# A change to a kernel

A Trainium2 kernel in raw Bass for eight cores. Each change is traced through the code before it is run; then its result is given, and at the end why.

## The inputs

From the reference program:

~~~python
kernel_name = 'mk_dlrm_tower_d1_rec_r8_9814b5'
~~~

The reference program's inputs, by name, type and shape, before any split over the cores:

~~~text
dense_ctx: float32 [2048, 16]
ids: int32 [2048, 40]
tbl_0: float32 [12500, 32]
tbl_1: float32 [1250, 32]
tbl_2: float32 [1000, 32]
tbl_3: float32 [12500, 32]
tbl_4: float32 [125000, 32]
tbl_5: float32 [125000, 32]
tbl_6: float32 [1000, 32]
tbl_7: float32 [125000, 32]
tbl_8: float32 [1250, 32]
tbl_9: float32 [1000, 32]
tbl_10: float32 [12500, 32]
tbl_11: float32 [1250, 32]
tbl_12: float32 [125000, 32]
tbl_13: float32 [12500, 32]
tbl_14: float32 [1250, 32]
tbl_15: float32 [1000, 32]
tbl_16: float32 [12500, 32]
tbl_17: float32 [12500, 32]
tbl_18: float32 [125000, 32]
tbl_19: float32 [12500, 32]
tbl_20: float32 [125000, 32]
tbl_21: float32 [1000, 32]
tbl_22: float32 [1000, 32]
tbl_23: float32 [1000, 32]
tbl_24: float32 [12500, 32]
tbl_25: float32 [12500, 32]
tbl_26: float32 [12500, 32]
tbl_27: float32 [1250, 32]
tbl_28: float32 [1000, 32]
tbl_29: float32 [1000, 32]
tbl_30: float32 [1000, 32]
tbl_31: float32 [12500, 32]
tbl_32: float32 [1000, 32]
tbl_33: float32 [1250, 32]
tbl_34: float32 [12500, 32]
tbl_35: float32 [1000, 32]
tbl_36: float32 [1000, 32]
tbl_37: float32 [1250, 32]
tbl_38: float32 [1000, 32]
tbl_39: float32 [12500, 32]
W_top1: float32 [796, 512]
b_top1: float32 [512]
W_top2: float32 [512, 256]
b_top2: float32 [256]
W_top3: float32 [256, 1]
L0_rec_W: float32 [780, 32, 32]
~~~

## The kernel

This version passes the check below. Lines that stand in the diff are not repeated here, as marked.

~~~python
# ... lines 1 to 3 stand in the diff
from concourse import mybir
from concourse.alu_op_type import AluOpType as ALU
F32 = mybir.dt.float32
I32 = mybir.dt.int32
ACT = mybir.ActivationFunctionType
CORES = 8
P = 128
FIELDS = 40
DIM = 32
PER = P // DIM
GROUPS = FIELDS // PER
BATCH = 2048
ROWS = BATCH // CORES
BT = ROWS // P
DENSE = 16
H1, H2 = 512, 256
M1, M2 = H1 // P, H2 // P
KIND = "HHGHGHGGGG"
HOT_AT = [n for n in range(GROUPS) if KIND[n] == "H"]
COLD_AT = [n for n in range(GROUPS) if KIND[n] == "G"]
HOT_GROUPS = len(HOT_AT)
SMALL = (2, 6, 9, 15, 21, 22, 23, 28, 29, 30, 32, 35, 36, 38, 1, 8, 11, 14, 27, 33)[:PER * HOT_GROUPS]
SMALL_ROWS = (1000,) * 14 + (1250,) * 6
HOT = len(SMALL)
GROUP_ROWS = [max(SMALL_ROWS[PER * g:PER * (g + 1)]) for g in range(HOT_GROUPS)]
LOW_BITS = [3 if rows <= 8 * P else 4 for rows in GROUP_ROWS]
LOW = [1 << bits for bits in LOW_BITS]
HIGH = [-(-rows // low) for rows, low in zip(GROUP_ROWS, LOW)]
PARTS = [low * DIM // P for low in LOW]
TABLE_COLS = [PER * low * DIM for low in LOW]
TABLE_AT = [sum(TABLE_COLS[:g]) for g in range(HOT_GROUPS + 1)]
COLD = tuple(f for f in range(FIELDS) if f not in SMALL)
ORDER = [0] * FIELDS
for _i, _n in enumerate(HOT_AT):
    ORDER[PER * _n:PER * (_n + 1)] = SMALL[PER * _i:PER * (_i + 1)]
for _i, _n in enumerate(COLD_AT):
    ORDER[PER * _n:PER * (_n + 1)] = COLD[PER * _i:PER * (_i + 1)]
DIAGONAL = (((0, (1, 2)), (2, (3,)), (3, (0,))), ((1, (2, 3)),))
TILES = 4
# ... lines 43 to 58 stand in the diff
UNITS = len(UNIT_LIST)
TWO_BLOCKS = 2 * P // (TILES * PER)
LAST = UNITS // TWO_BLOCKS * TWO_BLOCKS
ZBLOCKS = 2 * (UNITS // TWO_BLOCKS) + 1
SELS = P // (4 * PER)
assert UNITS - LAST == 2
def z_place(u, j):
    if u >= LAST:
        return ZBLOCKS - 1, DIM * j + PER * (u - LAST)
    r = u % TWO_BLOCKS
    return 2 * (u // TWO_BLOCKS) + j % 2, DIM * (2 * (r % 2) + j // 2) + PER * (r // 2)
FIRST_COL = []
_cols = 0
for _u in UNIT_LIST:
    if _u[0] == "quad":
        FIRST_COL.append(_cols if _u[2] == 0 else FIRST_COL[-1])
        _cols += 2 * P if _u[2] == 1 else 0
    else:
        FIRST_COL.append(_cols)
        _cols += TILES * P
W_COLS = _cols
PIECES = 3
def end_col(u):
    return FIRST_COL[u] + (2 if UNIT_LIST[u][0] == "quad" else TILES) * P
def tile_pairs(u):
    unit, out = UNIT_LIST[u], []
    for j in range(TILES):
        i, k = divmod(j, 2)
        if unit[0] == "quad":
            n, h = unit[1][k]
            q = 2 * unit[2] + i
            out.append((FIRST_COL[u] + P * k, [(q, PER * n + q, h, range(PER))]))
        elif unit[0] == "half":
            n, h = unit[1]
            out.append((FIRST_COL[u] + P * j, [(j, PER * n + j, h, range(PER))]))
        else:
            n = unit[1] + i
            out.append((FIRST_COL[u] + P * j, [(q, PER * n + q, n, places) for q, places in DIAGONAL[k]]))
    return out
def last_group(u):
    unit = UNIT_LIST[u]
    if unit[0] == "quad":
        return max(n for n, _ in unit[1])
    return unit[1][0] if unit[0] == "half" else unit[1] + 1
PIECE_ENDS = []
for _p in range(PIECES):
    _want = W_COLS * (_p + 1) // PIECES
    PIECE_ENDS.append(min((end_col(u) for u in range(UNITS) if end_col(u) >= _want), default=W_COLS))
PIECE_ENDS[-1] = W_COLS
PIECE_OF = [min(p for p in range(PIECES) if PIECE_ENDS[p] >= end_col(u)) for u in range(UNITS)]
T_RING = 3
# ... lines 110 to 188 stand in the diff
DRAINS = [x for x in ORDERED if x[0] in ("drain_hot", "drain_units")]
DRAIN_OF = {}
for _i, _x in enumerate(DRAINS):
    if _x[0] == "drain_hot":
        DRAIN_OF[PRODUCT_OF["hot", _x[2], _x[3]]] = _i
    else:
        DRAIN_OF[PRODUCT_OF["unit", _x[1]]] = DRAIN_OF[PRODUCT_OF["unit", _x[1] + 1]] = _i
DRAIN_OF_UNITS = {x[1]: i for i, x in enumerate(DRAINS) if x[0] == "drain_units"}
DRAIN_NUMBER = {x[1:]: i for i, x in enumerate(DRAINS)}
ZOUTS = [x[1] for x in ORDERED if x[0] == "zout"]
# ... lines 199 to 204 stand in the diff
        def sb(name, shape, dt=F32):
            return ctx.enter_context(nc.sbuf_tensor(name, shape, dt))
        def ps(name, shape):
            return ctx.enter_context(nc.psum_tensor(name, shape, F32))
        def sem(name):
            return ctx.enter_context(nc.semaphore(name))
        idx = sb("idx", [P, BT, FIELDS], I32)
        low = sb("low", [P, HOT_GROUPS, PER * ROWS], I32)
        high = sb("high", [P, PER * ROWS], I32)
        one_hots = sb("one_hots", [P, 2, PER, ROWS])
        consts_sb = sb("consts_sb", [P, CONSTS])
        table = sb("table", [P, TABLE_AT[-1]])
        gathered = sb("gathered", [P, len(COLD_AT), BT, P])
        emb = sb("emb", [P, GROUPS, ROWS])
        w_sb = sb("w_sb", [P, W_COLS])
        prod = sb("prod", [P, PROD_RING, TILES, ROWS])
        z = sb("z", [P, ZBLOCKS, ROWS])
        dense_sb = sb("dense_sb", [DENSE, ROWS + H1])
        dense, w1_dense = dense_sb[:, 0:ROWS], dense_sb[:, ROWS:]
        middle_sb = sb("middle_sb", [P, len(LATE), ROWS])
        w1_sb = sb("w1_sb", [P, ZBLOCKS, H1])
        w2_sb = sb("w2_sb", [P, M1, H2])
        h1 = sb("h1", [P, M1, ROWS])
        h2 = sb("h2", [P, M2, ROWS])
        y = sb("y_sb", [1, ROWS])
        blank = sb("blank", [P, ROWS])
        blank2 = sb("blank2", [P, 1])
        pause = sb("pause", [P, PAUSE])
        ident = consts_sb[:, IDENT:IDENT + P]
        sel = consts_sb[:, SEL:SEL + SELS * DIM].rearrange("p (r m) -> p r m", r=SELS)
        fold = consts_sb[:, FOLD:FOLD + DIM]
        row_number = consts_sb[:, ROW:ROW + 1]
        low_number = consts_sb[:, LOWS:LOWS + max(PARTS)]
        b1_sb = consts_sb[:, B1:B1 + M1]
        b2_sb = consts_sb[:, B2:B2 + M2]
        w3_sb = consts_sb[:, W3:W3 + M2]
        t_ps = ps("t_ps", [P, T_RING, TILES, ROWS])
        h1_ps = ps("h1_ps", [P, M1 - len(LATE), ROWS])
        z_ps = ps("z_ps", [P, 2, ROWS])
        idx_loaded = sem("idx_loaded")
        hot_loaded = [sem(f"hot_loaded{g}") for g in range(HOT_GROUPS)]
        consts_loaded = sem("consts_loaded")
        table_loaded = [sem(f"table_loaded{g}") for g in range(HOT_GROUPS)]
        dense_loaded = sem("dense_loaded")
        w_loaded = [sem(f"w_loaded{p}") for p in range(PIECES)]
        w1_loaded = sem("w1_loaded")
        w2_loaded = sem("w2_loaded")
        gather_done = [sem(f"gather_done{i}") for i in range(len(COLD_AT))]
        paused = sem("paused")
        blank_ready = sem("blank_ready")
        low_ready = sem("low_ready")
        high_ready = sem("high_ready")
        hot_ready = sem("hot_ready")
        t_ready = sem("t_ready")
        p_ready = sem("p_ready")
        drained = sem("drained")
        turned = sem("turned")
        emb_ready = sem("emb_ready")
        z_out = sem("z_out")
        middle_ready = sem("middle_ready")
        middle_out = sem("middle_out")
        h1_ready = sem("h1_ready")
        late_ready = sem("late_ready")
        b1_ready = sem("b1_ready")
        a1_ready = sem("a1_ready")
        h2_ready = sem("h2_ready")
        a2_ready = sem("a2_ready")
        y_ready = sem("y_ready")
        y_copied = sem("y_copied")
        y_stored = sem("y_stored")
        block = ctx.enter_context(nc.Block())
        @block.sync
        def _(sp):
            def load_hot(g):
                own = slice(TABLE_AT[g], TABLE_AT[g + 1])
                sp.dma_start(low[:, g, :], hot_ids[g:g + 1, :].broadcast_to([P, PER * ROWS])).then_inc(hot_loaded[g], 16)
                if g == 0:
                    sp.dma_start(consts_sb[:, :], consts).then_inc(consts_loaded, 16)
                sp.dma_start(table[0:HIGH[g], own], hot_tables[0:HIGH[g], own]).then_inc(table_loaded[g], 16)
            def load_weights(p):
                first = PIECE_ENDS[p - 1] if p else 0
                sp.dma_start(w_sb[:, first:PIECE_ENDS[p]], weights[:, first:PIECE_ENDS[p]]).then_inc(w_loaded[p], 16)
            sp.dma_start(idx[:, :, :], ids).then_inc(idx_loaded, 16)
            load_hot(0)
            load_hot(1)
            load_weights(0)
            for g in range(2, HOT_GROUPS):
                load_hot(g)
            load_weights(1)
            sp.dma_start(dense_sb[:, :], dense_w).then_inc(dense_loaded, 16)
            sp.dma_start(w1_sb[:, :, :], w1).then_inc(w1_loaded, 16)
            load_weights(2)
            sp.dma_start(w2_sb[:, :, :], w2).then_inc(w2_loaded, 16)
        @block.gpsimd
        def _(pool):
            pool.wait_ge(idx_loaded, 16)
            for i, n in enumerate(COLD_AT):
                for q in range(PER):
                    k = PER * n + q
                    for t in range(BT):
                        nc.gpsimd.indirect_dma_start(
                            gathered[:, i, t, DIM * q:DIM * (q + 1)], None, tables[ORDER[k]],
                            bass.IndirectOffsetOnAxis(ap=idx[:, t, k:k + 1], axis=0),
                        ).then_inc(gather_done[i], 16)
                        before = BT * (PER * i + q) + t
                        if before:
                            pool.wait_ge(paused, before)
                        nc.gpsimd.memset(pause[:, :], 0.0).then_inc(paused, 1)
        @block.tensor
        def _(pe):
            def warm():
                pe.wait_ge(blank_ready, 1)
                for _ in range(WARM):
                    nc.tensor.matmul(z_ps[:, 0, :], blank[:, 0:P], blank[:, :], start=True, stop=True)
            def slot_free(s):
                if s < T_RING:
                    return
                what = SLOTS[s - T_RING]
                if what[0] == "turn":
                    pe.wait_ge(emb_ready, what[1] + 1)
                elif what[0] == "middle":
                    pe.wait_ge(middle_out, 1)
                else:
                    pe.wait_ge(p_ready, PRODUCT_OF[what] + 1)
            def fill_hot(s):
                _, g, part = SLOTS[s]
                slot_free(s)
                if part == 0:
                    pe.wait_ge(table_loaded[g], 16)
                    pe.wait_ge(hot_ready, g + 1)
                for q in range(PER):
                    col = TABLE_AT[g] + LOW[g] * DIM * q + P * part
                    last = nc.tensor.matmul(t_ps[:, s % T_RING, q, :], table[0:HIGH[g], col:col + P],
                                            one_hots[0:HIGH[g], g % 2, q, :], start=True, stop=True)
                last.then_inc(t_ready, 1)
            def drain_hot(s, g, part):
                i = PRODUCT_OF["hot", g, part]
                if part == 0:
                    slot_free(s)
                if (g, part) == (0, 0):
                    pe.wait_ge(consts_loaded, 16)
                pe.wait_ge(p_ready, i + 1)
                for q in range(PER):
                    last = nc.tensor.matmul(t_ps[DIM * q:DIM * (q + 1), s % T_RING, 0, :], fold,
                                            prod[:, i % PROD_RING, q, :], start=(part == 0), stop=(part == PARTS[g] - 1))
                last.then_inc(drained, 1)
            def turn(s, n):
                i = COLD_AT.index(n)
                slot_free(s)
                pe.wait_ge(gather_done[i], 16 * PER * BT)
# ... lines 355 to 391 stand in the diff
                    pe.wait_ge(z_out, u // TWO_BLOCKS)
                pe.wait_ge(p_ready, i[1] + 1)
                if u < LAST:
                    r = u % TWO_BLOCKS // 2
                    for c in range(4):
                        last = nc.tensor.matmul(z_ps[DIM * c:DIM * (c + 1), :, :], sel[:, r, :],
                                                prod[:, i[c // 2] % PROD_RING, 2 * (c % 2):2 * (c % 2) + 2, :],
                                                start=(r == 0), stop=(r == SELS - 1))
                else:
                    for r in range(2):
                        for j in range(TILES):
# ... lines 403 to 455 stand in the diff
                    last = nc.tensor.matmul(t_ps[0:1, s3 % T_RING, 0, :], w3_sb[:, k:k + 1], h2[:, k, :],
                                            start=(k == 0), stop=(k == M2 - 1))
                last.then_inc(y_ready, 1)
            for step, *a in ORDERED:
                if step == "warm":
                    warm()
                elif step == "fill_hot":
                    fill_hot(*a)
                elif step == "drain_hot":
# ... lines 465 to 482 stand in the diff
        def _(act):
            def emb_out(s, n):
                done = nc.scalar.copy(emb[:, n, :], t_ps[:, s % T_RING, 0, :])
                if KIND[n] == "H":
                    done._wait_ge(drained, DRAIN_NUMBER[s, HOT_AT.index(n), PARTS[HOT_AT.index(n)] - 1] + 1)
                else:
                    done._wait_ge(turned, COLD_AT.index(n) + 1)
                done.then_inc(emb_ready, 1)
            def zout(blocks):
                u = TWO_BLOCKS * (blocks[0] // 2 + 1) - 2 if len(blocks) == 2 else LAST
                n = len(blocks)
# ... lines 494 to 507 stand in the diff
                                                bias=b2_sb[:, m:m + 1])
                    done._wait_ge(h2_ready, m + 1)
                    done.then_inc(a2_ready, 1)
                done = nc.scalar.copy(y[0:1, :], t_ps[0:1, s3 % T_RING, 0, :])
                done._wait_ge(y_ready, 1)
                done.then_inc(y_copied, 1)
                act.wait_ge(y_copied, 1)
                act.dma_start(out, y[0:1, :]).then_inc(y_stored, 16)
            act.wait_ge(blank_ready, 1)
            nc.scalar.activation(blank2[:, :], blank[:, 0:1], ACT.Relu)
            act.wait_ge(consts_loaded, 16)
            for step, *a in ORDERED:
                if step == "out":
# ... lines 521 to 528 stand in the diff
        @block.vector
        def _(dve):
            def one_hot(g):
                if g >= 1:
                    dve.wait_ge(hot_ready, g)
                dve.wait_ge(hot_loaded[g], 16)
                nc.vector.tensor_scalar(high[:, :], low[:, g, :], LOW_BITS[g], None,
                                        ALU.logical_shift_right).then_inc(high_ready, 1)
                dve.wait_ge(high_ready, g + 1)
                nc.vector.tensor_scalar(low[:, g, :], low[:, g, :], LOW[g] - 1, None,
                                        ALU.bitwise_and).then_inc(low_ready, 1)
                if g == 0:
                    dve.wait_ge(consts_loaded, 16)
                if g >= 2:
                    dve.wait_ge(t_ready, PRODUCT_OF["hot", g - 2, PARTS[g - 2] - 1] + 1)
                nc.vector.tensor_scalar(one_hots[0:HIGH[g], g % 2, :, :].rearrange("p q b -> p (q b)"),
                                        high[0:HIGH[g], :], row_number[0:HIGH[g]], None, ALU.is_equal).then_inc(hot_ready, 1)
            def product(i):
                what, s = PRODUCTS[i], PRODUCT_SLOT[i]
                if what[0] == "hot":
                    done = product_hot(i, s, *what[1:])
                else:
                    done = product_unit(i, s, what[1])
                done._wait_ge(t_ready, i + 1)
                done.then_inc(p_ready, 1)
            def product_hot(i, s, g, part):
                if part == 0:
                    dve.wait_ge(low_ready, g + 1)
                return nc.vector.scalar_tensor_tensor(prod[:, i % PROD_RING, :, :].rearrange("p q b -> p (q b)"), low[:, g, :],
                                                      low_number[:, part:part + 1],
                                                      t_ps[:, s % T_RING, :, :].rearrange("p q b -> p (q b)"),
                                                      ALU.is_equal, ALU.mult)
            def product_unit(i, s, u):
                unit = UNIT_LIST[u]
                result, first = (x.rearrange("p (i k) b -> p i k b", i=2) for x in
                                 (prod[:, i % PROD_RING, :, :], t_ps[:, s % T_RING, :, :]))
                if unit[0] == "quad":
                    h, g = (x[1] for x in unit[1])
                    second = emb[:, h:g + 1:max(g - h, 1), :].unsqueeze(1)
                elif unit[0] == "half":
                    second = emb[:, unit[1][1]:unit[1][1] + 1, :].unsqueeze(1)
                else:
                    second = emb[:, unit[1]:unit[1] + 2, :].unsqueeze(2)
                return nc.vector.tensor_tensor(result, first, second.broadcast_to([P, 2, 2, ROWS]), ALU.mult)
            def layer1_out(s):
# ... lines 574 to 580 stand in the diff
                if step == "one_hot":
# ... lines 582 to 594 stand in the diff
ROW = FOLD + DIM
LOWS = ROW + 1
B1 = LOWS + max(PARTS)
B2 = B1 + M1
W3 = B2 + M2
CONSTS = W3 + M2 + 3
def pair_number(i, j):
    return i * FIELDS - i * (i + 1) // 2 + (j - i - 1)
def pair_of(first, second):
    return pair_number(min(first, second), max(first, second)), first > second
def build(shapes):
    nc = bass.Bass("TRN2", target_bir_lowering=False)
    aps = {k: nc.dram_tensor(k, shape, mybir.dt.from_np(dtype), kind="ExternalInput").ap()
           for k, (shape, dtype) in shapes.items()}
    out = nc.dram_tensor("y", (1, ROWS), F32, kind="ExternalOutput").ap()
    tower(nc, aps["ids"], aps["hot_ids"], aps["consts"], aps["hot_tables"], aps["dense_w"],
          {f: aps[f"tbl_{f}"] for f in COLD}, aps["weights"], aps["w1"], aps["w2"], out)
    return nc
def kernel(**inputs):
    from concourse.bass_utils import run_bass_kernel_spmd
    a = {k: np.asarray(v) for k, v in inputs.items()}
    pairs = a["L0_rec_W"]
    turned = pairs.transpose(0, 2, 1)
    weights = np.zeros((PER, DIM, W_COLS // DIM, DIM), np.float32)
    w1 = np.zeros((P, ZBLOCKS, H1), np.float32)
    for u in range(UNITS):
        for j, (col, fields) in enumerate(tile_pairs(u)):
            block, row = z_place(u, j)
            for q, field, h, places in fields:
                for p in places:
                    k, is_turned = pair_of(ORDER[field], ORDER[PER * h + p])
                    weights[q, :, col // DIM + p, :] = turned[k] if is_turned else pairs[k]
                    w1[row + p, block] = a["W_top1"][k]
    consts = np.zeros((P, CONSTS), np.float32)
    consts[np.arange(P), IDENT + np.arange(P)] = 1.0
    for r in range(SELS):
        for p in range(PER):
            consts[DIM * p:DIM * (p + 1), SEL + DIM * r + PER * r + p] = 1.0
    consts[np.arange(P), FOLD + np.arange(P) % DIM] = 1.0
    consts[:, ROW] = np.arange(P)
    for part in range(max(PARTS)):
        consts[:, LOWS + part] = P // DIM * part + np.arange(P) // DIM
    consts[:, B1:B1 + M1] = a["b_top1"].reshape(M1, P).T
    consts[:, B2:B2 + M2] = a["b_top2"].reshape(M2, P).T
    consts[:, W3:W3 + M2] = a["W_top3"].reshape(M2, P).T
    hot_tables = np.zeros((P, TABLE_AT[-1]), np.float32)
    for i, f in enumerate(SMALL):
        g, q = divmod(i, PER)
        rows = np.zeros((HIGH[g] * LOW[g], DIM), np.float32)
        rows[:SMALL_ROWS[i]] = a[f"tbl_{f}"]
        col = TABLE_AT[g] + LOW[g] * DIM * q
        hot_tables[:HIGH[g], col:col + LOW[g] * DIM] = rows.reshape(HIGH[g], LOW[g] * DIM)
    shared = {
        "weights": weights.reshape(P, W_COLS),
        "w1": w1,
        "consts": consts,
        "hot_tables": hot_tables,
        "w2": np.ascontiguousarray(a["W_top2"].reshape(M1, P, H2).transpose(1, 0, 2)),
    }
    for f in COLD:
        shared[f"tbl_{f}"] = np.ascontiguousarray(a[f"tbl_{f}"])
    ids = a["ids"][:, list(ORDER)].reshape(CORES, BT, P, FIELDS).transpose(0, 2, 1, 3)
    hot_ids = a["ids"][:, list(SMALL)].reshape(CORES, ROWS, HOT_GROUPS, PER).transpose(0, 2, 3, 1)
    hot_ids = hot_ids.reshape(CORES, HOT_GROUPS, PER * ROWS)
    dense_t = a["dense_ctx"].reshape(CORES, ROWS, DENSE).transpose(0, 2, 1)
    dense_w = [np.concatenate([dense_t[c], a["W_top1"][-DENSE:]], axis=1) for c in range(CORES)]
    maps = [{**shared, "ids": np.ascontiguousarray(ids[c]), "hot_ids": np.ascontiguousarray(hot_ids[c]),
             "dense_w": np.ascontiguousarray(dense_w[c])}
            for c in range(CORES)]
    nc = build({k: (v.shape, v.dtype) for k, v in maps[0].items()})
    r = run_bass_kernel_spmd(nc, maps, core_ids=list(range(CORES)))
    return np.concatenate([r.results[c]["y"].reshape(ROWS, 1) for c in range(CORES)])
~~~

## The check

Each version is built for the chip and then run in the instruction-level simulator with its race detector on. The run must end, and the outputs must be finite and agree with the reference within bounds. A version can fail by a data race, a semaphore race, a deadlock, NaN or inf, wrong values, a read of memory that it has not written, or a refusal by the build. The simulator fills memory that was never written with NaN and refuses most reads of bytes that still belong to an earlier tile.

## Change 1, to the kernel above

~~~diff
--- before.py
+++ after.py
@@ -1,3 +1,4 @@
+import math
 from contextlib import ExitStack
 import numpy as np
 import concourse.bass as bass
@@ -43,16 +44,18 @@
 def all_units():
     halves = [(n, h) for n in range(GROUPS) for h in range(n)]
     at = [[] for _ in range(GROUPS)]
-    waiting = []
+    waiting, diagonals = [], []
     for n in range(GROUPS):
         waiting += [(m, h) for m, h in halves if m == n]
         while len(waiting) > 1:
             two = sorted((waiting.pop(0), waiting.pop(0)), key=lambda x: x[1])
             at[n] += [("quad", two, 0), ("quad", two, 1)]
         if n % 2:
-            at[n].append(("diagonal", n - 1))
-    for half in waiting:
-        at[GROUPS - 1].append(("half", half))
+            diagonals.append(("diagonal", n - 1))
+        if len(diagonals) == 2:
+            at[n] += diagonals
+            diagonals = []
+    at[GROUPS - 1] += diagonals + [("half", half) for half in waiting]
     return at
 UNITS_AT = all_units()
 UNIT_LIST = [u for us in UNITS_AT for u in us]
@@ -110,79 +113,183 @@
 PROD_RING = 8
 WARM = 8
 PAUSE = 240
-LATE = (2, 3)
+EARLY, LATE = (0, 1), (2, 3)
 MIDDLE = 4
-LAYER2_ORDER = (0, 2, 1, 3)
+HOT_IDS_AT = (15, 38, 64, 77)
+TABLES_AT = (34, 42, 67, 93)
+WEIGHTS_AT = (77, 105, 128)
+LAYER1_AT = 130
+GATHER_AT, GATHER_STEP = 17, 27
+START = 17
+MATMUL_TO_OTHER, TO_MATMUL = 0.6, 0.45
+ONE_HOT, PRODUCT, COPY, COPY2 = 5.1, 2.7, 1.2, 1.6
+class Plan:
+    def __init__(self):
+        self.order = [("warm",)]
+        self.slots = []
+        self.free = [0.0] * T_RING
+        self.pe, self.dve, self.act = START, 0.0, 0.0
+        self.emb = []
+        self.one_hot = []
+        self.filled = [0] * HOT_GROUPS
+        self.folded = [0] * HOT_GROUPS
+        self.hot_product = {}
+        self.fold_slot = {}
+        self.unit = 0
+        self.undrained = []
+        self.z_at = {}
+        self.z_free = 0.0
+        self.middle_out = None
+        layer1 = [("middle", k, m) for k in ("dense", *range(MIDDLE)) for m in LATE]
+        layer1 += [("early", k, m) for k in ("dense", *range(ZBLOCKS - 1)) for m in EARLY]
+        layer1 += [("late", k, m) for k in ("middle", *range(MIDDLE, ZBLOCKS - 1)) for m in LATE]
+        layer1 += [(kind, ZBLOCKS - 1, m) for kind, ms in (("early", EARLY), ("late", LATE)) for m in ms]
+        self.layer1 = layer1
+    def slot(self, *what):
+        self.slots.append(what)
+        return len(self.slots) - 1
+    def slot_at(self, ahead=0):
+        return max(self.free[(len(self.slots) + i) % T_RING] for i in range(ahead + 1))
+    def one_hots_before(self, time):
+        while len(self.one_hot) < HOT_GROUPS:
+            g = len(self.one_hot)
+            if g >= 2 and self.filled[g - 2] < PARTS[g - 2]:
+                return
+            start = max(self.dve, HOT_IDS_AT[g])
+            if start + ONE_HOT > time:
+                return
+            self.dve = start + ONE_HOT
+            self.one_hot.append(self.dve)
+            self.order.append(("one_hot", g))
+    def product(self, s):
+        self.dve = max(self.dve, self.pe + MATMUL_TO_OTHER) + PRODUCT
+        self.free[s % T_RING] = self.dve
+        return self.dve
+    def copied(self, length):
+        self.act = max(self.act, self.pe + MATMUL_TO_OTHER) + length
+        return self.act
+    def could_start(self):
+        out = []
+        hot = next((g for g in range(HOT_GROUPS) if self.folded[g] < PARTS[g]), None)
+        n = len(self.emb)
+        if hot is not None and HOT_AT[hot] == n:
+            filled, folded = self.filled[hot], self.folded[hot]
+            if filled < PARTS[hot] and filled - folded < 2:
+                self.one_hots_before(math.inf)
+                out.append((max(self.slot_at(), TABLES_AT[hot], self.one_hot[hot]), 1, ("fill_hot", hot, filled)))
+            if filled > folded and (folded or filled > 1):
+                ready = self.hot_product[hot, folded]
+                out.append((ready if folded else max(ready, self.slot_at()), 1, ("drain_hot", hot, folded)))
+        elif n < GROUPS:
+            i = COLD_AT.index(n)
+            out.append((max(self.slot_at(), GATHER_AT + GATHER_STEP * (i + 1)), 1, ("turn", n)))
+        u = self.unit
+        if u < UNITS and max(last_group(u), last_group(u + 1)) < n and len(self.undrained) < 2:
+            out.append((max(self.slot_at(1), self.emb[last_group(u)], self.emb[last_group(u + 1)],
+                            WEIGHTS_AT[PIECE_OF[u + 1]]), 0, ("fill_two", u)))
+        if self.undrained:
+            u, ready = self.undrained[0]
+            out.append((ready if u % TWO_BLOCKS else max(ready, self.z_free), 2, ("drain_units", u)))
+        if self.layer1:
+            kind, k, m = self.layer1[0]
+            ready = LAYER1_AT if k == "dense" else self.slot_at() if k == "middle" else self.z_at.get(k)
+            if kind == "early" and k == "dense":
+                ready = max(ready, self.middle_out)
+            if ready is not None and (k != "middle" or u == UNITS):
+                out.append((max(ready, LAYER1_AT), 3, ("layer1", kind, k, m)))
+        return [(max(self.pe, ready + TO_MATMUL), rank, step) for ready, rank, step in out if ready < math.inf]
+    def choose(self):
+        steps = self.could_start()
+        if not steps:
+            return None
+        first = min(steps, key=lambda x: (round(2 * x[0]), x[1]))
+        others = [x for x in steps if x[1] < 3]
+        if first[1] == 3 and others and first[0] + 1 > min(x[0] for x in others) + 0.7:
+            first = min(others, key=lambda x: (round(2 * x[0]), x[1]))
+        return first
+    def take(self, start, step):
+        kind, *a = step
+        if kind == "fill_hot":
+            g, part = a
+            self.one_hots_before(start + 4)
+            s = self.slot("hot", g, part)
+            self.pe = start + 4
+            self.order.append(("fill_hot", s))
+            self.hot_product[g, part] = self.product(s)
+            self.filled[g] += 1
+        elif kind == "drain_hot":
+            g, part = a
+            if part == 0:
+                self.fold_slot[g] = self.slot("turn", HOT_AT[g])
+                self.free[self.fold_slot[g] % T_RING] = math.inf
+            s = self.fold_slot[g]
+            self.pe = start + 1
+            self.order.append(("drain_hot", s, g, part))
+            self.folded[g] += 1
+            if self.folded[g] == PARTS[g]:
+                self.free[s % T_RING] = self.copied(COPY)
+                self.emb.append(self.act)
+                self.order.append(("out", s, HOT_AT[g]))
+        elif kind == "turn":
+            s = self.slot("turn", a[0])
+            self.pe = start + 1.4
+            self.free[s % T_RING] = self.copied(COPY)
+            self.emb.append(self.act)
+            self.order += [("turn", s, a[0]), ("out", s, a[0])]
+        elif kind == "fill_two":
+            u = a[0]
+            length = 2 if UNIT_LIST[u][0] == "quad" else 4
+            self.one_hots_before(start + length)
+            self.pe = start + length
+            s = [self.slot("unit", u), self.slot("unit", u + 1)]
+            self.order.append(("fill_two", s, u))
+            self.product(s[0])
+            self.undrained.append((u, self.product(s[1])))
+            self.unit += 2
+        elif kind == "drain_units":
+            u = self.undrained.pop(0)[0]
+            self.pe = start + 2
+            self.order.append(("drain_units", u))
+            if (u + 2) % TWO_BLOCKS == 0 or u + 2 == UNITS:
+                blocks = sorted({z_place(u, j)[0] for j in range(TILES)})
+                self.order.append(("zout", blocks))
+                self.z_free = self.copied(COPY2)
+                self.z_at.update({k: self.z_free for k in blocks})
+        else:
+            self.layer1.pop(0)
+            self.pe = start + 1
+            if a[1:] == ["middle", LATE[0]]:
+                self.slot("late")
+            self.order.append(step)
+            if a == ["middle", MIDDLE - 1, LATE[-1]]:
+                self.order.append(("middle_out",))
+                self.middle_out = self.copied(COPY2)
 def steps():
-    order = [("warm",), ("one_hot", 0), ("one_hot", 1)]
-    slots = []
-    products = []
-    waiting = []
-    layer1 = []
-    def slot(*what):
-        slots.append(what)
-        if what[0] in ("hot", "unit"):
-            products.append(what)
-        return len(slots) - 1
-    def drain_two():
-        u = waiting.pop(0)
-        waiting.pop(0)
-        order.append(("drain_units", u))
-        if (u + 2) % TWO_BLOCKS == 0 or u + 2 == UNITS:
-            blocks = sorted({z_place(u, j)[0] for j in range(TILES)})
-            order.append(("zout", blocks))
-            layer1.extend([("rest",)] + [("layer1", k, m) for k in blocks for m in range(M1) if m not in LATE])
-    def piece_of_layer1():
-        if layer1:
-            order.append(layer1.pop(0))
-    unit = 0
-    for n in range(GROUPS):
-        if KIND[n] == "H":
-            g = HOT_AT.index(n)
-            while len(waiting) > 1:
-                drain_two()
-            order += [("fill_hot", slot("hot", g, 0)), ("fill_hot", slot("hot", g, 1))]
-            s = slot("turn", n)
-            for part in range(PARTS[g]):
-                order.append(("drain_hot", s, g, part))
-                if part + 2 < PARTS[g]:
-                    order.append(("fill_hot", slot("hot", g, part + 2)))
-            order.append(("out", s, n))
-            if g + 2 < HOT_GROUPS:
-                order.append(("one_hot", g + 2))
-        else:
-            if n == GROUPS - 1:
-                order.append(("middle", slot("middle")))
-            s = slot("turn", n)
-            order += [("turn", s, n), ("out", s, n)]
-        if n + 1 < GROUPS and KIND[n + 1] == "H" and n < 1:
-            continue
-        ready = [u for m in range(n + 1) for u in range(UNITS) if u >= unit and UNIT_LIST[u] in UNITS_AT[m]]
-        while ready:
-            if UNIT_LIST[ready[0]][0] == "quad":
-                two = [ready.pop(0), ready.pop(0)]
-                order.append(("fill_two", [slot("unit", u) for u in two], two))
-            else:
-                two = [ready.pop(0)]
-                order.append(("fill_one", slot("unit", two[0]), two[0]))
-            unit += len(two)
-            while len(waiting) > 1:
-                drain_two()
-            piece_of_layer1()
-            piece_of_layer1()
-            waiting.extend(two)
-    while len(waiting) > 1:
-        drain_two()
-    last_ones = [x for x in layer1 if x != ("rest",)]
-    early = [x for x in last_ones if x[1] < ZBLOCKS - 1]
-    order[-2:-2] = early
-    order += last_ones[len(early):]
-    late = slot("late")
-    before_last = next(i for i, x in enumerate(order) if x == ("zout", [ZBLOCKS - 1])) - 1
-    order[before_last:before_last] = [("late_layer1", late, k, m) for k in range(MIDDLE, ZBLOCKS - 1) for m in LATE]
-    order += [("late_layer1", late, ZBLOCKS - 1, m) for m in LATE]
-    order.append(("layers23", slot("layer2"), slot("layer3")))
-    return order, slots, products
+    plan = Plan()
+    while (step := plan.choose()) is not None:
+        plan.take(step[0], step[2])
+    assert plan.unit == UNITS and not plan.undrained and not plan.layer1
+    plan.order.append(("layers23", plan.slot("layer2"), plan.slot("layer3")))
+    return plan.order, plan.slots, [what for what in plan.slots if what[0] in ("hot", "unit")]
+def four_wide(u):
+    todo = [(i, j, q, col, field // PER) for i in range(2) for j, (col, fields) in enumerate(tile_pairs(u + i))
+            for q, field, _, _ in fields]
+    order = []
+    while todo:
+        now = []
+        for x in todo:
+            if all(x[2] != y[2] and (x[0], x[1] // 2) != (y[0], y[1] // 2) for y in now):
+                now.append(x)
+        order += now
+        todo = [x for x in todo if x not in now]
+    summed = [len(fields) > 1 for i in range(2) for _, fields in tile_pairs(u + i)]
+    out = []
+    for at, (i, j, q, col, n) in enumerate(order):
+        before = [(x[0], x[1] // 2) for x in order[:at]] if any(summed[TILES * i:TILES * (i + 1)]) else []
+        out.append((i, j, q, col, n, (i, j // 2) not in before, (i, j) not in [x[:2] for x in order[at + 1:]],
+                    i not in [x[0] for x in order[at + 1:]]))
+    return out
+FOUR_WIDE = {u: four_wide(u) for u in range(0, UNITS, 2)}
 ORDERED, SLOTS, PRODUCTS = steps()
 PRODUCT_OF = {what: i for i, what in enumerate(PRODUCTS)}
 PRODUCT_SLOT = [SLOTS.index(what) for what in PRODUCTS]
@@ -199,6 +306,9 @@
 ZOUT_OF = {k: i for i, ks in enumerate(ZOUTS) for k in ks}
 assert [x[2] for x in ORDERED if x[0] == "out"] == list(range(GROUPS))
 FIRST_OF_GROUP = [u for u in range(UNITS) if last_group(u) > max([last_group(v) for v in range(u)], default=-1)]
+LATE_SLOT = SLOTS.index(("late",))
+_layer1 = [x[1:] for x in ORDERED if x[0] == "layer1" and x[2] not in ("dense", "middle")]
+FIRST_OF_Z = [x for i, x in enumerate(_layer1) if ZOUT_OF[x[1]] not in [ZOUT_OF[y[1]] for y in _layer1[:i]]]
 FIRST_OF_PIECE = [u for u in range(UNITS) if PIECE_OF[u] not in [PIECE_OF[v] for v in range(u)]]
 def tower(nc, ids, hot_ids, consts, hot_tables, dense_w, tables, weights, w1, w2, out):
     with ExitStack() as ctx:
@@ -355,37 +465,23 @@
                 for t in range(BT):
                     last = nc.tensor.transpose(t_ps[:, s % T_RING, 0, P * t:P * (t + 1)], gathered[:, i, t, :], ident)
                 last.then_inc(turned, 1)
-            def tile(s, u, j):
-                col, fields = tile_pairs(u)[j]
-                q, f = fields[0][:2]
-                rows = slice(DIM * q, DIM * (q + 1)) if UNIT_LIST[u][0] == "quad" else slice(0, P)
-                return nc.tensor.matmul(t_ps[:, s % T_RING, j, :], w_sb[rows, col:col + P],
-                                        emb[rows, f // PER, :], start=True, stop=True)
             def unit_ready(u):
                 if u in FIRST_OF_PIECE:
                     pe.wait_ge(w_loaded[PIECE_OF[u]], 16)
                 if u in FIRST_OF_GROUP:
                     pe.wait_ge(emb_ready, last_group(u) + 1)
-            def fill_one(s, u):
+            def fill_two(s, u):
                 unit_ready(u)
-                slot_free(s)
-                for j in range(TILES):
-                    last = tile(s, u, j)
-                last.then_inc(t_ready, 1)
-            def fill_two(s, u):
-                unit_ready(u[0])
-                unit_ready(u[1])
-                if s[0] >= T_RING and not SLOTS[s[0] - T_RING][0] == SLOTS[s[1] - T_RING][0] == "unit":
+                unit_ready(u + 1)
+                if s[0] >= T_RING and not {SLOTS[i - T_RING][0] for i in s} <= {"unit", "hot"}:
                     slot_free(s[0])
                 slot_free(s[1])
-                tile(s[0], u[0], 0)
-                tile(s[0], u[0], 2)
-                tile(s[1], u[1], 0)
-                tile(s[1], u[1], 2)
-                tile(s[0], u[0], 1)
-                tile(s[0], u[0], 3).then_inc(t_ready, 1)
-                tile(s[1], u[1], 1)
-                tile(s[1], u[1], 3).then_inc(t_ready, 1)
+                for i, j, q, col, n, first, last, ends in FOUR_WIDE[u]:
+                    rows = slice(DIM * q, DIM * (q + 1))
+                    done = nc.tensor.matmul(t_ps[:, s[i] % T_RING, j, :], w_sb[rows, col:col + P], emb[rows, n, :],
+                                            start=first, stop=last, skip_group_check=True)
+                    if ends:
+                        done.then_inc(t_ready, 1)
             def drain_units(u):
                 i = PRODUCT_OF["unit", u], PRODUCT_OF["unit", u + 1]
                 if u % TWO_BLOCKS == 0 and u:
@@ -403,53 +499,45 @@
                             last = nc.tensor.matmul(z_ps[DIM * j:DIM * (j + 1), 0, :], sel[:, r, :],
                                                     prod[:, i[r] % PROD_RING, j, :], start=(r == 0), stop=(r == 1))
                 last.then_inc(drained, 1)
-            def layer1(k, m):
-                if m == 0:
-                    pe.wait_ge(z_out, ZOUT_OF[k] + 1)
-                if (k, m) == (0, 0):
+            def layer1(kind, k, m):
+                i = m % len(LATE)
+                into = t_ps[:, LATE_SLOT % T_RING, i, :] if kind == "late" else h1_ps[:, i, :]
+                if (kind, k, i) == ("middle", "dense", 0):
                     pe.wait_ge(w1_loaded, 16)
                     pe.wait_ge(dense_loaded, 16)
-                    for i in range(M1 - len(LATE)):
-                        nc.tensor.matmul(h1_ps[:, i, :], w1_dense[:, P * i:P * (i + 1)], dense,
-                                         start=(i == 0), stop=False, skip_group_check=True)
-                last = nc.tensor.matmul(h1_ps[:, m, :], w1_sb[:, k, P * m:P * (m + 1)], z[:, k, :],
-                                        start=False, stop=(k == ZBLOCKS - 1), skip_group_check=True)
-                if k == ZBLOCKS - 1 and m == M1 - len(LATE) - 1:
-                    last.then_inc(h1_ready, 1)
-            def middle(s):
-                slot_free(s)
-                for i, m in enumerate(LATE):
-                    nc.tensor.matmul(t_ps[:, s % T_RING, i, :], w1_dense[:, P * m:P * (m + 1)], dense,
-                                     start=(i == 0), stop=False, skip_group_check=True)
-                for k in range(MIDDLE):
-                    for i, m in enumerate(LATE):
-                        last = nc.tensor.matmul(t_ps[:, s % T_RING, i, :], w1_sb[:, k, P * m:P * (m + 1)], z[:, k, :],
-                                                start=False, stop=(k == MIDDLE - 1), skip_group_check=True)
-                last.then_inc(middle_ready, 1)
-            def late_layer1(s, k, m):
-                i = LATE.index(m)
-                if (k, i) == (MIDDLE, 0):
-                    slot_free(s)
-                    for j in range(len(LATE)):
-                        nc.tensor.matmul(t_ps[:, s % T_RING, j, :], ident, middle_sb[:, j, :],
-                                         start=(j == 0), stop=False, skip_group_check=True)
-                last = nc.tensor.matmul(t_ps[:, s % T_RING, i, :], w1_sb[:, k, P * m:P * (m + 1)], z[:, k, :],
-                                        start=False, stop=(k == ZBLOCKS - 1), skip_group_check=True)
-                if (k, m) == (ZBLOCKS - 1, LATE[-1]):
-                    last.then_inc(late_ready, 1)
+                if (kind, k, i) == ("early", "dense", 0):
+                    pe.wait_ge(middle_out, 1)
+                if (k, i) == ("middle", 0):
+                    slot_free(LATE_SLOT)
+                if k == "dense":
+                    pair = w1_dense[:, P * m:P * (m + 1)], dense
+                elif k == "middle":
+                    pair = ident, middle_sb[:, i, :]
+                else:
+                    pair = w1_sb[:, k, P * m:P * (m + 1)], z[:, k, :]
+                    if (kind, k, m) in FIRST_OF_Z:
+                        pe.wait_ge(z_out, ZOUT_OF[k] + 1)
+                done = nc.tensor.matmul(into, *pair, start=(k in ("dense", "middle") and i == 0),
+                                        stop=(k == (MIDDLE if kind == "middle" else ZBLOCKS) - 1), skip_group_check=True)
+                if (kind, k, m) == ("middle", MIDDLE - 1, LATE[-1]):
+                    done.then_inc(middle_ready, 1)
+                elif (kind, k) == ("early", ZBLOCKS - 1):
+                    done.then_inc(h1_ready, 1)
+                elif (kind, k) == ("late", ZBLOCKS - 1):
+                    done.then_inc(late_ready, 1)
             def layers23(s2, s3):
                 pe.wait_ge(w2_loaded, 16)
                 slot_free(s2)
                 slot_free(s3)
-                for k in LAYER2_ORDER:
+                for k in range(M1):
                     if k in LATE:
                         pe.wait_ge(b1_ready, LATE.index(k) + 1)
                     else:
                         pe.wait_ge(a1_ready, k + 1)
                     for m in range(M2):
                         last = nc.tensor.matmul(t_ps[:, s2 % T_RING, 2 * m, :], w2_sb[:, k, P * m:P * (m + 1)], h1[:, k, :],
-                                                start=(k == LAYER2_ORDER[0]), stop=(k == LAYER2_ORDER[-1]))
-                        if k == LAYER2_ORDER[-1]:
+                                                start=(k == 0), stop=(k == M1 - 1))
+                        if k == M1 - 1:
                             last.then_inc(h2_ready, 1)
                 for k in range(M2):
                     pe.wait_ge(a2_ready, k + 1)
@@ -465,18 +553,12 @@
                     drain_hot(*a)
                 elif step == "turn":
                     turn(*a)
-                elif step == "fill_one":
-                    fill_one(*a)
                 elif step == "fill_two":
                     fill_two(*a)
                 elif step == "drain_units":
                     drain_units(*a)
                 elif step == "layer1":
                     layer1(*a)
-                elif step == "middle":
-                    middle(*a)
-                elif step == "late_layer1":
-                    late_layer1(*a)
                 elif step == "layers23":
                     layers23(*a)
         @block.scalar
@@ -494,14 +576,14 @@
                 done = nc.scalar.copy(z[:, blocks[0]:blocks[0] + n, :], z_ps[:, 0:n, :])
                 done._wait_ge(drained, DRAIN_OF_UNITS[u] + 1)
                 done.then_inc(z_out, 1)
-            def middle(s):
-                done = nc.scalar.copy(middle_sb[:, :, :], t_ps[:, s % T_RING, 0:len(LATE), :])
+            def middle():
+                done = nc.scalar.copy(middle_sb[:, :, :], h1_ps[:, :, :])
                 done._wait_ge(middle_ready, 1)
                 done.then_inc(middle_out, 1)
             def layers123(s2, s3):
-                for m in range(M1 - len(LATE)):
+                for m in EARLY:
                     done = nc.scalar.activation(h1[:, m, :], h1_ps[:, m, :], ACT.Relu, bias=b1_sb[:, m:m + 1])
-                    done._wait_ge(h1_ready, 1)
+                    done._wait_ge(h1_ready, m + 1)
                     done.then_inc(a1_ready, 1)
                 for m in range(M2):
                     done = nc.scalar.activation(h2[:, m, :], t_ps[:, s2 % T_RING, 2 * m, :], ACT.Relu,
@@ -521,8 +603,8 @@
                     emb_out(*a)
                 elif step == "zout":
                     zout(*a)
-                elif step == "middle":
-                    middle(*a)
+                elif step == "middle_out":
+                    middle()
                 elif step == "layers23":
                     layers123(*a)
             act.wait_ge(y_stored, 16)
@@ -574,7 +656,7 @@
                 for i, m in enumerate(LATE):
                     done = nc.vector.tensor_scalar(h1[:, m, :], t_ps[:, s % T_RING, i, :], b1_sb[:, m:m + 1], 0.0,
                                                    ALU.add, ALU.max)
-                    done._wait_ge(late_ready, 1)
+                    done._wait_ge(late_ready, i + 1)
                     done.then_inc(b1_ready, 1)
             nc.vector.memset(blank[:, :], 0.0).then_inc(blank_ready, 1)
             for step, *a in ORDERED:
@@ -582,13 +664,11 @@
                     one_hot(*a)
                 elif step == "fill_hot":
                     product(PRODUCT_OF[SLOTS[a[0]]])
-                elif step == "fill_one":
-                    product(PRODUCT_OF[SLOTS[a[0]]])
                 elif step == "fill_two":
                     for s in a[0]:
                         product(PRODUCT_OF[SLOTS[s]])
                 elif step == "layers23":
-                    layer1_out(SLOTS.index(("late",)))
+                    layer1_out(LATE_SLOT)
 IDENT = 0
 SEL = IDENT + P
 FOLD = SEL + SELS * DIM
~~~

### Trace

1. The hunks, in order.
 - `math` is imported.
 - `all_units` emits diagonals two at a time, and puts any leftover diagonal before the leftover half in `at[GROUPS - 1]`.
 - `Plan` and `steps` replace the hand-made order. They touch `SLOTS`, `PRODUCTS` and the six `t_ps` banks.
 - `four_wide` and `FOUR_WIDE` give the matmul order, the start and stop flags, and the `t_ready` flag of each pair of units.
 - `LATE_SLOT` and `FIRST_OF_Z` are new tables.
 - `fill_one` and `tile` go, and `fill_two` takes every pair.
 - `layer1` merges three routines, and the middle sums move into `h1_ps`.
 - `h1_ready` and `late_ready` are now incremented twice each, with waits `m + 1` and `i + 1`.
 - The ACT and DVE dispatch follows.

2. Unit list. There are 45 halves. They give 22 quad pairs (44 units) and one half. Diagonals arise at n = 1, 3, 5, 7, 9. Units 6 and 7 are diagonals 0 and 2; units 30 and 31 are diagonals 4 and 6. `at[GROUPS - 1] += diagonals + [...]` makes unit 48 `("diagonal", 8)` and unit 49 the half. UNITS is 50, LAST is 48, and `assert UNITS - LAST == 2` holds. Every quad pair starts on an even number, so `FOUR_WIDE[u]` pairs match.

3. Weight pieces. `W_COLS` = 5632 + 2560 + 512 = 8704. The ends are 3072 (unit 17), 5888 (unit 33) and 8704. Each is a unit boundary, so no unit straddles two pieces. `FIRST_OF_PIECE` waits cover every read of `w_sb`.

4. Can the planner jam on a fold slot? `self.free[...] = math.inf` blocks that slot until folding ends, and only hot group 3 has PARTS 4 (the others have 2). Running the plan: slots 13, 16 take its parts 0 and 1, slots 14, 15 take units 2 and 3, and the fold slot is 17. At pe = 108.5, `fill_hot` part 2 could start at 108.9 and `fill_two` of unit 4 at 111.6, so part 2 takes slot 18. Then `slot_at(1)` is infinite for `fill_two`, and part 3 takes slot 19. Part 3 is folded at about 122.65 and `free` becomes finite. There is no jam.

5. Slot reuse in `fill_two`. The first wait is skipped only if both earlier holders are "unit" or "hot". `slot_free(s[1])` then waits for the later product, and DVE issues products in slot order. This closes. The `prod` ring of 8 is also likely safe: at most two undrained pairs plus two hot products are open, and the Trainium skill says matmuls complete in program order.

6. `four_wide` on a quad pair. The order is q0, q1, q2, q3 into banks (0,0), (0,1), (1,0), (1,1), then the same again. Unit u ends at position 5 and unit u+1 at position 7. DVE's wait `done._wait_ge(t_ready, i + 1)` assumes exactly this: the n-th increment belongs to the n-th product. Does it hold for the other pairs?

7. Diagonal pair (6, 7). Sixteen matmuls fall into four full rounds. By bank, the q values are 0,2,3,1; then 2,0,1,3; then 3,1,0,2; then 1,3,2,0. In the last round unit 6 ends at position 13 and unit 7 at position 15. The increments are in order. The start flag goes only to the first matmul of each bank, so its other column half finds clear bits and overwrites, and later fields add. The values are right.

8. Last pair (48, 49). `todo` as (i, j, q): (0,0,0) (0,0,2) (0,0,3) (0,1,1) (0,2,0) (0,2,2) (0,2,3) (0,3,1) (1,0,0) (1,1,1) (1,2,2) (1,3,3). The test is `x[2] != y[2] and (x[0], x[1] // 2) != (y[0], y[1] // 2)`.
 - Round 1: (0,0,0), (0,2,2), (1,1,1), (1,3,3).
 - Round 2: (0,0,2), (0,2,0). Then (1,0,0) meets q0 and (1,2,2) meets q2, so both are refused.
 - Round 3: (0,0,3), (0,3,1), (1,0,0), (1,2,2).
 - Round 4: (0,1,1), (0,2,3).
 Unit 49's last matmul is position 9. Unit 48's is position 11.

9. What follows from that? `if ends: done.then_inc(t_ready, 1)` fires first at position 9, for unit 49. Products are numbered by slot: unit 48 is product N-2 and unit 49 is product N-1. DVE's product of unit 48 waits `t_ready >= N - 1`, which the increment at position 9 meets. It then reads all of `t_ps[:, s % T_RING, :, :]` of unit 48. Positions 10 and 11 still write tile 1 (all of its values) and tile 2 (its q = 3 share) of that slot. No other wait stands between: `p_ready` and `drained` come later. The read overlaps, or at least is unordered with, two matmul writes to the same bytes. Nothing in the code closes this.

10. Layer 1. The middle sums share the `h1_ps` bank. `start` on the first dense matmul clears the bank, ACT copies after `middle_ready`, and the early dense matmul waits `middle_out`. `FIRST_OF_Z` holds the first reader of each `z_out` value, and `w1_loaded`, `dense_loaded` come first. The late slot L is followed only by L+1 and L+2, which are other ring places. This part closes.

11. Finer waits. `h1_ps` is [128, 2, 256] fp32 = 2048 bytes, one bank. ACT's read of m = 0 needs only `h1_ready >= 1`, while the matmul (early, 6, 1) writes the other half of the same bank. `late_ready` is alike: halves 0 and 1 of the late slot share a bank between DVE and PE. The Trainium skill's PSUM page says a TensorE write against another engine's access to one bank and quadrant collides even at disjoint columns, and that the guard goes by bank and quadrant, not by address. This is a second fault, of bank-conflict kind.

12. Weighing. The plan builds, every wait has an increment, and no deadlock shows. The swapped `t_ready` increments of units 48 and 49 come first in program order and stand on every schedule: DVE may read bytes that two later matmuls write. The shared-bank reads of step 11 come after and are the same kind. Wrong values could follow, but the race detector should meet the unordered access first. The forecast is a data race on `t_ps` at the last pair of units.

Verdict before the run: it fails with a data race (chance of passing: 4 in 100).

### Result

The version failed with a data race.

~~~text
PsumBankConflict: PSUM bank conflict (core 0): PE WRITE(t_ps) and the earlier PE WRITE(t_ps) both use PSUM bank 0, partitions 0-31, and nothing orders them: the earlier instruction is PE instruction #130 and engine PE is only synchronized with PE instructions through #126. PSUM collision: two Tensor Engine matmuls from different row tiles (stationary operands at SBUF partitions 0 and 64, tiling mode 32x128) write the same PSUM bank quadrant (partitions 0-127 and 0-127) without ordering. The PE array runs different row tiles of one tiling mode concurrently; on trn2 this is NRT error 1004 (PSUM_COLLISION) at 4 or more fp32 columns per matmul and silently wrong sums at 1-2 columns.
Prior Instruction I-441 :  PE Matmult out=[dt.float32@t_ps_set:[[3072, 128], [1, 256]]] in=[dt.float32@emb_set:[[2560, 32], [1, 256]], dt.float32@w_sb_set+768:[[8704, 32], [1, 128]]] start_tensor_calc=True stop_tensor_calc=False tile_size=(32, 128) tile_position=(0, 0) 
Current Instruction I-445 :  PE Matmult out=[dt.float32@t_ps_set:[[3072, 128], [1, 256]]] in=[dt.float32@emb_set+163840:[[2560, 32], [1, 256]], dt.float32@w_sb_set+557824:[[8704, 32], [1, 128]]] start_tensor_calc=False stop_tensor_calc=False tile_size=(32, 128) tile_position=(64, 0) 
~~~

## Trying a fix

The message names two matmuls on bank 0 of `t_ps`, from stationary rows 0 and 64. Both use weight column 768: offset 557824 is 64 * 8704 + 768. That is `FIRST_COL` of unit 6, a diagonal. `four_wide` splits its tile 0 into fields q = 0, 2, 3, and `rows = slice(DIM * q, DIM * (q + 1))` makes them different row tiles. Its rounds separate banks only within a round, so nothing orders #130 against the next. Unit 49, the half, has the same slip: tiles 0 and 1 share a bank. A repair can give each bank one row tile between waits. Full-row matmuls do, over zero weight blocks. They also mend step 8's swapped `t_ready` order. Step 11's partial `h1_ready` and `late_ready` waits need both counts.

~~~diff
--- before.py
+++ after.py
@@ -273,4 +273,7 @@
     return plan.order, plan.slots, [what for what in plan.slots if what[0] in ("hot", "unit")]
 def four_wide(u):
+    if UNIT_LIST[u][0] != "quad":
+        return [(i, j, None, col, fields[0][1] // PER, True, True, j == TILES - 1)
+                for i in range(2) for j, (col, fields) in enumerate(tile_pairs(u + i))]
     todo = [(i, j, q, col, field // PER) for i in range(2) for j, (col, fields) in enumerate(tile_pairs(u + i))
             for q, field, _, _ in fields]
@@ -478,5 +481,5 @@
                 slot_free(s[1])
                 for i, j, q, col, n, first, last, ends in FOUR_WIDE[u]:
-                    rows = slice(DIM * q, DIM * (q + 1))
+                    rows = slice(0, P) if q is None else slice(DIM * q, DIM * (q + 1))
                     done = nc.tensor.matmul(t_ps[:, s[i] % T_RING, j, :], w_sb[rows, col:col + P], emb[rows, n, :],
                                             start=first, stop=last, skip_group_check=True)
@@ -584,5 +587,5 @@
                 for m in EARLY:
                     done = nc.scalar.activation(h1[:, m, :], h1_ps[:, m, :], ACT.Relu, bias=b1_sb[:, m:m + 1])
-                    done._wait_ge(h1_ready, m + 1)
+                    done._wait_ge(h1_ready, len(EARLY))
                     done.then_inc(a1_ready, 1)
                 for m in range(M2):
@@ -657,5 +660,5 @@
                     done = nc.vector.tensor_scalar(h1[:, m, :], t_ps[:, s % T_RING, i, :], b1_sb[:, m:m + 1], 0.0,
                                                    ALU.add, ALU.max)
-                    done._wait_ge(late_ready, i + 1)
+                    done._wait_ge(late_ready, len(LATE))
                     done.then_inc(b1_ready, 1)
             nc.vector.memset(blank[:, :], 0.0).then_inc(blank_ready, 1)
~~~

Quad pairs keep one row tile per bank. Diagonals and the half become one full-row matmul per tile, and each unit's increment follows its own fourth tile, so products and `t_ready` agree. Every matmul has one start over its columns, and the unused weights are zero. `h1_ready` and `late_ready` both reach 2, so no wait hangs. The remaining risk is a hidden fault in the planned order, in the slot reuse or the `prod` ring; it seems small. Chance of passing: 84 in 100.

The patched version passed the check.

The run confirms that the patched version passes in the simulator; it was not run on a chip. The patch cures the fault: no bank of `t_ps` is written from two row tiles between waits. It gives up the four-wide split for the five diagonals and the half, six of the 50 units; the 44 quad units keep it. The `h1_ready` and `late_ready` hunks were not run alone, so neither is proven needed by a run.

## Why change 1 failed

The rule that decides the case stands in the message and on the Trainium skill's PSUM page: matmuls from different row tiles of one tiling mode must not write one PSUM bank and quadrant unordered, whatever columns they use. Before the change `slice(0, P)` protected the diagonals and the half.

A chip would be harmed: the page measured error 1004 at 4 or more fp32 columns, and these matmuls have 256.

The trace in hindsight. The forecast of a data race on `t_ps` named the right buffer, but by a wrong cause: step 9's early `t_ready` increment, not the PE pair reported.

Step 7, "The values are right": incomplete, since it left out the order of the writes. Its own order for a bank of unit 6, q 0, 2, 3, 1, is four different row tiles writing one bank unordered.

Step 12, the forecast of a race "at the last pair of units": false. Its "come first in program order" holds only against the shared-bank reads of step 11. The pair of units 6 and 7, which step 7 had passed, precedes units 48 and 49, and the run stopped there.

Step 9's fault recounts correctly (unit 49 ends at position 9, unit 48 at 11), but no run reported it. The patched version lacks it, since the pair's matmuls now go unit by unit, each ending with its own increment. Step 11's shared-bank fault was not reported either; the patched version lacks it, since ACT and DVE wait for both increments. Step 4's times are a hand simulation that no message confirms.

To carry over. When matmuls are split into narrower row tiles and reordered, list for each PSUM bank and 32-partition quadrant the stationary start partitions of all writers between waits, across rounds as well as within one. Two row tiles of one tiling mode that write there with nothing to order them can collide, even when they write disjoint columns.
